# A change to a kernel

A Trainium2 kernel in raw Bass. Each change is traced through the code before it is run; then its result is given, and at the end why.

## The inputs

From the reference program:

~~~python
kernel_name = 'mk_adaln_ffn_d2_seqx_r8_380e8b'
~~~

The reference program's inputs, by name, type and shape:

~~~text
x: float32 [128, 32, 512]
cond_128: float32 [128, 128]
fside_S_0: float32 [32]
L0_cond_W0: float32 [128, 128]
L0_cond_b0: float32 [128]
L0_cond_W1: float32 [128, 128]
L0_cond_b1: float32 [128]
L0_cond_W2: float32 [128, 8]
L0_cond_b2: float32 [8]
L0_cond_weight: float32 [8, 32, 32, 1]
L0_cond_bias_k: float32 [8, 32]
L0_ffn_W_base: float32 [512, 512]
L0_ffn_b_base: float32 [512]
L0_ffn_lora_A: float32 [16, 8, 512]
L0_ffn_lora_B: float32 [16, 512, 8]
L0_ffn_router_W: float32 [16, 512]
L0_ffn_router_b: float32 [16]
L0_ffn_domain_prior: float32 [16]
L0_ffn_active: int32 [4]
L1_cond_weight: float32 [32, 8, 9]
L1_cond_c_weight: float32 [32, 128]
L1_ffn_base_W: float32 [512, 512]
L1_ffn_gate_W: float32 [28, 512]
L1_ffn_lora_A: float32 [28, 8, 512]
L1_ffn_lora_B: float32 [28, 512, 8]
~~~

## The kernel

This version passes the check below. Parts that the changes do not touch are left out, as marked.

~~~python
import numpy as np
import concourse.bass as bass
from concourse import mybir
from contextlib import ExitStack
P = 128
BATCH, CH, D = 128, 32, 512
BT = P // CH
NT = BATCH // BT
HC = D // P
NPH, NQ = 4, D // 4
GROUPS, GC, TAPS = 4, 8, 9
CG = BT * GROUPS
WIN = 12
KIM = WIN * GC
KC = KIM + BT
NQP = NQ + 2
E0, ACT0, R = 16, 4, 8
L0N = ACT0 * R
ZS = R + 1
Z0N = ACT0 * ZS
E1 = 28
L1N = E1 * R
H1N = L1N + E1
HB = L1N // 2
K1 = HB
K0 = 3 * L0N + 5
MK = 8
UA = 3
PHASED_OUT = True
SCALING = 2.0
EPS = 1e-12
UNROLL, LAG = 4, 2
C_COND, C_W0, C_W1, C_W2, C_B2, C_B0, C_B1, C_FS, C_CW = 0, 128, 256, 384, 392, 400, 401, 402, 434
C_END = C_CW + CH
class Tile:
    def __init__(self, i, c):
        self.i, self.c = i, c
    def __add__(self, n):
        return Tile(self.i, self.c + n)
    def n(self):
        return self.c if self.i is None else self.i * UNROLL + self.c
    def mod(self, m):
        return self.c % m
    def over(self, m):
        return self.c // m if self.i is None else self.i * (UNROLL // m) + self.c // m
    def count(self, of=1, part=1):
        return self.c * of + part if self.i is None else self.i * (UNROLL * of) + (self.c * of + part)
    def live(self):
        return self.i is not None or 0 <= self.c < NT
def steps(engine, step, first, last, loop_from, loops):
    for c in range(first, loop_from):
        step(Tile(None, c))
    with engine.Fori(0, loops) as i:
        for u in range(UNROLL):
            step(Tile(i, loop_from + u))
    for c in range(loop_from + loops * UNROLL, last + 1):
        step(Tile(None, c))
def build(nc, x, xt, pack, kw, rows_a, rows_b, router, active, b_base, w0, w1, a1, b1, wc, out):
    f32, f32r, i32, u32 = mybir.dt.float32, mybir.dt.float32r, mybir.dt.int32, mybir.dt.uint32
    ALU = mybir.AluOpType
    ACT = mybir.ActivationFunctionType
    X = mybir.AxisListType.X
    ctx = ExitStack()
    with ctx:
        def sb(name, shape, dt=f32):
            return ctx.enter_context(nc.sbuf_tensor(name, shape, dt))
        def pb(name, banks=1):
            return ctx.enter_context(nc.psum_tensor(name, [P, banks * 512], f32))
        def sem(name):
            return ctx.enter_context(nc.semaphore(name))
        scratch = nc.dram_tensor("x1_scratch", (NT, P, NPH, NQP), f32, kind="Internal").ap()
        pack_sb = sb("pack_sb", [P, C_END])
        kw_sb = sb("kw_sb", [MK, CH * CH + CH])
        rows_sb = sb("rows_sb", [P, HC, E0, ZS])
        b1_sb = sb("b1_sb", [K1, 2, D])
        rt_sb = sb("rt_sb", [1, 2, E0])
        act_sb = sb("act_sb", [1, ACT0], i32)
        b0_raw = sb("b0_raw", [K0, D])
        w_sb = sb("w_sb", [P, HC, D])
        a1_sb = sb("a1_sb", [P, HC, H1N])
        wc_sb = sb("wc_sb", [KC, 2, GROUPS, NPH * GC])
        w0_hi = sb("w0_hi", [P, HC, Z0N + D], f32r)
        w0_lo = sb("w0_lo", [P, HC, Z0N + D], f32r)
# ... lines 84 to 93 left out
        ident = sb("ident", [P, P])
        ident_r = sb("ident_r", [P, P], f32r)
# ... lines 96 to 102 left out
        m2 = sb("m2", [P, BATCH])
        am = sb("am", [P, MK])
        am_max = sb("am_max", [P, 1])
        am_exp = sb("am_exp", [P, MK])
        am_sum = sb("am_sum", [P, 1])
        am_rec = sb("am_rec", [P, 1])
        att = sb("att", [P, MK])
        att_t = sb("att_t", [MK, BATCH])
        beta0 = sb("beta0", [P, NT])
        beta1 = sb("beta1", [P, CH])
        beta1_rows = sb("beta1_rows", [KC, NT, CH])
        beta5 = sb("beta5", [P, NT, 5])
        rs0 = sb("rs0", [P, Z0N])
        prior = sb("prior", [1, E0])
# ... lines 117 to 122 left out
        xt_sb = sb("xt_sb", [P, 4, HC * P])
        xt_hi = sb("xt_hi", [P, 2, HC * P], f32r)
# ... lines 125 to 159 left out
        p_u, p_y0, p_chy, p_t = pb("p_u", 2), pb("p_y0", 2), pb("p_chy", 3), pb("p_t")
        p_cv, p_h1, p_y1 = p_chy[:, 0:512], p_chy[:, 512:1024], p_chy[:, 1024:1536]
        p_mix = p_chy[:, 512:1536]
        p_g1t = p_t[0:K1, 0:2 * P].rearrange("p (a n) -> p a n", a=2)
        p_g0t = p_t[0:K0, 2 * P:3 * P]
        NY = D // 2
        ZA, ZB, ZE = 512 - Z0N - NY, 512, 512 + NY
        HALVES = {"a": (slice(ZA, ZB), slice(0, Z0N + NY)), "b": (slice(ZB, ZE), slice(Z0N + NY, Z0N + D))}
        p_z0 = p_y0[:, ZA:ZA + Z0N]
        p_x1 = p_y0[:, ZA + Z0N:ZE]
        ld_pack, ld_kw, ld_rows_a, ld_rows_b, ld_rt = sem("ld_pack"), sem("ld_kw"), sem("ld_rows_a"), sem("ld_rows_b"), sem("ld_rt")
# ... lines 171 to 174 left out
        xt_loaded = [sem(f"xt_loaded{n}") for n in range(4)]
# ... lines 176 to 178 left out
        zeroed_id, ident_done, ones_done = sem("zeroed_id"), sem("ident_done"), sem("ones_done")
        iotas_done, mix_zeroed, x1_padded = sem("iotas_done"), sem("mix_zeroed"), sem("x1_padded")
        batch_rows_done, lomask_0, lomask_1, lomask_2, lomask_done = sem("batch_rows_done"), sem("lomask_0"), sem("lomask_1"), sem("lomask_2"), sem("lomask_done")
        u1_mm, m1_done = sem("u1_mm"), sem("m1_done")
        u2_mm, m2_done = sem("u2_mm"), sem("m2_done")
        am_mm, am_done, am_max_done, am_exp_done = sem("am_mm"), sem("am_done"), sem("am_max_done"), sem("am_exp_done")
        am_rec_done, att_done, att_t_mm, att_t_done = sem("am_rec_done"), sem("att_done"), sem("att_t_mm"), sem("att_t_done")
        beta1_mm, beta1_done, beta0_mm, beta0_done = sem("beta1_mm"), sem("beta1_done"), sem("beta0_mm"), sem("beta0_done")
        beta1_moved, wc_beta_done = sem("beta1_moved"), sem("wc_beta_done")
        mix_mm, mix_act_done, mix_dve_done = sem("mix_mm"), sem("mix_act_done"), sem("mix_dve_done")
        raw_act_done, raw_dve_done, mix_rest_done = sem("raw_act_done"), sem("raw_dve_done"), sem("mix_rest_done")
        iota_e_done, a0_done, a0_hi_done, a0_lo_done = sem("iota_e_done"), sem("a0_done"), sem("a0_hi_done"), sem("a0_lo_done")
        ident_r_done = sem("ident_r_done")
        ones_r_done, w0_hi_dve, rsw0_mm, rsw0_done = sem("ones_r_done"), sem("w0_hi_dve"), sem("rsw0_mm"), sem("rsw0_done")
# ... lines 193 to 197 left out
        zrow_mm, rs0_done, vlog_done, vall_done = sem("zrow_mm"), sem("rs0_done"), sem("vlog_done"), sem("vall_done")
# ... lines 199 to 201 left out
        xt_hi_done, xt_lo_done, mixt_hi_done, mixt_lo_done = sem("xt_hi_done"), sem("xt_lo_done"), sem("mixt_hi_done"), sem("mixt_lo_done")
# ... lines 203 to 218 left out
        block = ctx.enter_context(nc.Block())
        def is_last(tile):
            return tile.i is None and tile.c == NT - 1
        def at(tile, c):
            return tile.i is None and tile.c == c
        def y1_bank(tile):
            return p_u[:, 0:512] if is_last(tile) else p_y1
        def after(eng, semaphore, tile, ahead=0, of=1, part=1):
            t = tile + ahead
            if t.live():
                eng.wait_ge(semaphore, t.count(of, part))
        def after_dma(eng, semaphores, tile, ahead=0, count=16):
            t = tile + ahead
            if t.live():
                m = len(semaphores)
                eng.wait_ge(semaphores[t.mod(m)], (t.over(m) + 1) * count)
        p_mlp, p_rs0, p_vrow = p_y0[:, 512:512 + P], p_y0[:, 640:640 + Z0N], p_y0[:, 680:680 + ACT0]
        p_am, p_att, p_beta0 = p_t[:, 0:MK], p_t[0:MK, P:2 * P], p_t[:, 2 * P:2 * P + NT]
        p_beta1, p_rsw0 = p_cv[:, 0:CH], p_cv
        def by_phases(a):
            return a[:].rearrange("p (a r o) -> p a r o", r=NPH, o=GC)
        def by_group(a):
            return a.rearrange("p r (a o) -> p a r o", o=GC)
        def mix_blocks(tiles, n, b):
            rows = slice(b * CH, (b + 1) * CH)
            return (mix[rows, tiles, b * CH + n:(b + 1) * CH:BT],
                    p_mix[n * CH:(n + 1) * CH, :].rearrange("p (m t b) -> p t b m", b=BT, t=NT)[:, tiles, b])
        RAW = CH // BT * BATCH // 2
        def raw_blocks(n, b):
            rows = slice(b * CH, (b + 1) * CH)
            return (mix[rows, REST, b * CH + n:(b + 1) * CH:BT],
                    mix_raw[n * CH:(n + 1) * CH, :].rearrange("p (m t b) -> p t b m", b=BT, t=NT)[:, REST, b])
        def by_slot(z):
            return z.rearrange("p (s n) -> p s n", n=ZS)
        FIRST, REST = slice(0, UNROLL), slice(UNROLL, NT)
        W0_ORDER = (0, 2, 1, 3)
        MIX_FIRST, MIX_REST = BT * BT // 2, BT * BT
        @block.sync
        def _(sp):
            def load_w0(c):
                sp.dma_start(w_sb[:, c, :], w0[:, c * D:(c + 1) * D]).then_inc(ld_w0[c], 16)
            def load_xt(t):
                sp.dma_start(xt_sb[:, t % 4, :], xt[t]).then_inc(xt_loaded[t % 4], 16)
            sp.dma_start(pack_sb[:], pack).then_inc(ld_pack, 16)
            sp.dma_start(act_sb[:], active).then_inc(ld_act, 16)
            sp.dma_start(kw_sb[:], kw).then_inc(ld_kw, 16)
            load_xt(0)
            for c in W0_ORDER:
# ... lines 267 to 275 left out
            for n in range(2):
                sp.dma_start(b0_raw[3 * L0N + 3 + n:3 * L0N + 4 + n], b_base).then_inc(copied_b, 16)
            sp.dma_start(x_sb[:, 0, :], x_v[0]).then_inc(x_loaded[0], 16)
            sp.dma_start(a1_sb[:], a1.rearrange("p (c n) -> p c n", c=HC)).then_inc(ld_a1, 16)
            load_xt(3)
            sp.wait_ge(beta1_done, 1)
            for b in range(BT):
                sp.dma_start(beta1_rows[KIM + b:KIM + b + 1], beta1[b:BATCH:BT, :]).then_inc(beta1_moved, 16)
            sp.wait_ge(ld_rows_b, 16 * ACT0)
            for n in range(1, 3):
                sp.dma_start(b0_raw[n * L0N:(n + 1) * L0N], b0_raw[0:L0N]).then_inc(copied_b, 16)
            sp.dma_start(x_sb[:, 1, :], x_v[1]).then_inc(x_loaded[1], 16)
            for n in range(2):
# ... lines 289 to 295 left out
            def step(s):
                if (s + -1).live():
                    v = s + -1
                    after_dma(sp, x1_stored, v)
                    after(sp, cv_mm, v, -2)
                    for j in range(WIN // NPH):
                        rows = slice(j * NPH * GC, (j + 1) * NPH * GC)
                        sp.dma_start(win[rows, v.mod(2)], windows[v.n()][:, :, j:j + NQ]).then_inc(win_loaded[v.mod(2)], 16)
                if (s + 2).live():
                    after(sp, x1_done, s, -2)
                    sp.dma_start(x_sb[:, (s + 2).mod(4), :], x_v[(s + 2).n()]).then_inc(x_loaded[(s + 2).mod(4)], 16)
                if (s + 5).live():
                    t = s + 5
                    after(sp, xt_lo_done, t, -4)
                    sp.dma_start(xt_sb[:, t.mod(4), :], xt[t.n()]).then_inc(xt_loaded[t.mod(4)], 16)
                if (s + -3).live():
                    v = s + -3
                    after(sp, y_done, v)
                    sp.dma_start(out_v[v.n()], y_sb[:, v.mod(2), :]).then_inc(y_stored[v.mod(2)], 16)
                if s.live():
                    after(sp, x1_done, s)
                    sp.dma_start(scratch[s.n()], x1[:, s.mod(4)]).then_inc(x1_stored[s.mod(4)], 16)
# ... lines 318 to 321 left out
        def _(pool):
# ... lines 323 to 361 left out
            def step(s):
                if s.live():
                    if at(s, 0):
                        pool.wait_ge(beta5_done, 1)
                    after(pool, wc_beta_done, s, -1)
                    after(pool, g0_tr, s, -1)
                    pool.tensor_copy(g0s[:, 3 * L0N:K0], beta5[:, s.n(), :]).then_inc(g0_beta_done, 1)
                    if at(s, 1):
                        pool.wait_ge(raw_act_done, 1)
                        pool.wait_ge(raw_dve_done, 1)
                        pool.wait_ge(mix_zeroed, NT // UNROLL)
                    if at(s, 1) or at(s, 2):
                        pool.wait_ge(g0_beta_done, s.c + 1)
                        for n in range(2 * s.c - 2, 2 * s.c):
                            for b in range(BT):
                                pool.tensor_copy(*raw_blocks(n, b)).then_inc(mix_rest_done, 1)
                                pool.wait_ge(mix_rest_done, n * BT + b + 1)
                if s.live():
                    if at(s, 0):
                        pool.wait_ge(beta1_moved, 16 * BT)
                    if at(s, 1) or at(s, 2):
                        pool.wait_ge(mix_rest_done, MIX_REST // 2 * s.c)
                    after(pool, g0_beta_done, s)
                    after(pool, cv_mm, s, -2)
                    pool.tensor_copy(wc_sb[KIM:KC, s.mod(2)].rearrange("b g (r o) -> b g r o", r=NPH),
                                     beta1_rows[KIM:KC, s.n(), :].rearrange("b (g o) -> b g o", g=GROUPS).unsqueeze(2)
                                     .to_broadcast([BT, GROUPS, NPH, GC])).then_inc(wc_beta_done, 1)
            steps(pool, step, 0, NT + 1, 3, 6)
        @block.scalar
        def _(act):
            act.dma_start(rt_sb[:], router.rearrange("p (a e) -> p a e", a=2)).then_inc(ld_rt, 16)
            def xt_high(t):
                after_dma(act, xt_loaded, t)
                after(act, u_mm["a"], t, -2)
                after(act, u_mm["b"], t, -2)
                nc.scalar.copy(xt_hi[:, t.mod(2)], xt_sb[:, t.mod(4)]).then_inc(xt_hi_done, 1)
            def mix_high(t):
                if t.i is None and t.c in (0, UNROLL):
                    if t.c == 0:
                        act.wait_ge(mix_act_done, MIX_FIRST)
                        act.wait_ge(mix_dve_done, MIX_FIRST)
                    else:
                        act.wait_ge(mix_rest_done, MIX_REST)
                after(act, mixed_mm, t, -4)
                nc.scalar.copy(mix_hi[:, t.mod(4)], mix[:, t.n(), :]).then_inc(mixt_hi_done, 1)
            def u_high(t, half):
                banks, cols = HALVES[half]
                after(act, u_mm[half], t)
                after(act, mixed_mm, t, -4)
                nc.scalar.copy(u_hi[:, t.mod(4), cols], p_u[:, banks]).then_inc(u_hi_done[half], 1)
            def mix_copies(tiles, ns):
                for n in ns:
                    for b in range(BT):
                        nc.scalar.copy(*mix_blocks(tiles, n, b)).then_inc(mix_act_done, 1)
            def w0_high(c):
                act.wait_ge(ld_w0[c], 16)
                nc.scalar.copy(w0_hi[:, c, Z0N:Z0N + D], w_sb[:, c]).then_inc(w0_hi_act, 1)
            act.wait_ge(eps_done, 1)
            nc.scalar.activation(prior_log[:], prior[:], ACT.Ln).then_inc(vlog_done, 1)
            act.wait_ge(u1_mm, 1)
            nc.scalar.activation(m1[:], p_mlp, ACT.Gelu, bias=pack_sb[:, C_B0:C_B0 + 1]).then_inc(m1_done, 1)
            act.wait_ge(u2_mm, 1)
            nc.scalar.activation(m2[:], p_mlp, ACT.Gelu, bias=pack_sb[:, C_B1:C_B1 + 1]).then_inc(m2_done, 1)
            act.wait_ge(am_max_done, 1)
            nc.scalar.activation(am_exp[:], am[:], ACT.Exp, bias=am_max[:], accum_out=am_sum[:]).then_inc(am_exp_done, 1)
            w0_high(1)
            w0_high(3)
            first, second, third = (Tile(None, t) for t in range(3))
            xt_high(second)
            act.wait_ge(a0_done, ACT0)
            nc.scalar.copy(w0_hi[:, :, 0:Z0N], a0[:]).then_inc(a0_hi_done, 1)
            u_high(first, "b")
            act.wait_ge(mix_zeroed, 1)
            act.wait_ge(mix_mm, 1)
            mix_copies(FIRST, range(BT // 2))
            u_high(first, "a")
            mix_high(first)
            xt_high(third)
            mix_high(second)
            nc.scalar.copy(mix_raw[:, 0:RAW], p_mix[:, 0:RAW]).then_inc(raw_act_done, 1)
            act.wait_ge(rsw0_mm, 1)
            nc.scalar.copy(b0_raw[3 * L0N:3 * L0N + 3], p_rsw0[3 * L0N:3 * L0N + 3]).then_inc(rsw0_done, 1)
            def step(s):
                if (s + -3).live():
                    after(act, g1_tr, s, -3)
                    nc.scalar.copy(g1t_hi[:], p_g1t).then_inc(g1t_hi_done, 1)
                def c1_high(v):
                    after(act, c1_tr, v)
                    after(act, y1_mm, v, -2)
                    nc.scalar.copy(by_group(c1_hi[:, v.mod(2)]), by_phases(c1)).then_inc(c1_hi_done, 1)
                def z0_exponent(v):
                    after(act, z0_nmax_done, v)
                    nc.scalar.activation(z0_exp[:], by_slot(z0[:])[:, :, R], ACT.Exp, bias=z0_nmax[:],
                                         accum_out=z0_sum[:]).then_inc(z0_exp_done, 1)
                if at(s, 2):
                    z0_exponent(s)
                if (s + -LAG).live() and not is_last(s + -LAG):
                    c1_high(s + -LAG)
                if s.live() and not is_last(s) and not at(s, 2):
                    z0_exponent(s)
                early = at(s, 0) or at(s, 1)
                if at(s, 0):
                    act.wait_ge(rsw0_done, 1)
                    act.wait_ge(ld_rows_b, 16 * ACT0)
                    act.wait_ge(copied_b, 16 * 4)
                    nc.scalar.copy(b0_round[:], b0_raw[:]).then_inc(b0_round_done, 1)
                if not early and (s + 2).live():
                    mix_high(s + 2)
                if not early and (s + 4).live():
# ... lines 471 to 476 left out
                if s.live():
                    after(act, g0_tr, s)
                    nc.scalar.copy(g0t[:], p_g0t).then_inc(g0t_done, 1)
                if (s + -LAG).live():
                    after(act, ntop_done, s, -LAG)
# ... lines 482 to 489 left out
                if at(s, 0):
# ... lines 491 to 493 left out
                    act.wait_ge(ld_a1, 16)
                    nc.scalar.copy(a1_hi[:], a1_sb[:]).then_inc(a1_hi_done, 1)
                    mix_high(s + 2)
                    u_high(t + 1, "a")
                if at(s, 1):
                    xt_high(s + 3)
                    mix_high(s + 2)
                    act.wait_ge(ld_w1, 16)
                    nc.scalar.copy(w1_hi[:, 0:HC // 2], w_sb[:, 0:HC // 2]).then_inc(w1_hi_done, 1)
                    u_high(t + 1, "b")
                    nc.scalar.copy(w1_hi[:, HC // 2:HC], w_sb[:, HC // 2:HC]).then_inc(w1_hi_done, 1)
                    u_high(t + 1, "a")
                    xt_high(s + 4)
                if at(s, 2):
                    act.wait_ge(ld_b1, 16)
                    nc.scalar.copy(b1_hi[:], b1_sb[:]).then_inc(b1_hi_done, 1)
            steps(act, step, 0, NT + 2, 3, 6)
        @block.vector
        def _(dve):
            V = nc.vector
# ... lines 514 to 517 left out
            dve.wait_ge(ld_rt, 16)
            V.tensor_scalar(prior[:], rt_sb[:, 1], EPS, None, ALU.add).then_inc(eps_done, 1)
            def xt_low(t):
                after(dve, xt_hi_done, t)
                V.tensor_tensor(xt_lo[:, t.mod(2)], xt_sb[:, t.mod(4)], xt_hi[:, t.mod(2)].bitcast(f32),
                                ALU.subtract).then_inc(xt_lo_done, 1)
            first, second, third = (Tile(None, t) for t in range(3))
            def mix_low(t, wait=None):
                after(dve, mixt_hi_done, t)
                if wait is not None:
                    wait()
                V.tensor_tensor(mix_lo[:, t.mod(4)], mix[:, t.n(), :], mix_hi[:, t.mod(4)].bitcast(f32),
                                ALU.subtract).then_inc(mixt_lo_done, 1)
            def w0_high(c, n):
                dve.wait_ge(ld_w0[c], 16)
                V.tensor_copy(w0_hi[:, c, Z0N:Z0N + D], w_sb[:, c]).then_inc(w0_hi_dve, 1)
                dve.wait_ge(w0_hi_dve, n)
            def w0_low(c):
                V.tensor_tensor(w0_lo[:, c, Z0N:Z0N + D], w_sb[:, c], w0_hi[:, c, Z0N:Z0N + D].bitcast(f32),
                                ALU.subtract).then_inc(w0_lo_done, 1)
            def u_low(t, half):
                banks, cols = HALVES[half]
                after(dve, u_hi_done[half], t)
                V.tensor_tensor(u_lo[:, t.mod(4), cols], p_u[:, banks], u_hi[:, t.mod(4), cols].bitcast(f32),
                                ALU.subtract).then_inc(u_lo_done[half], 1)
            def mix_copies(tiles, ns):
                for n in ns:
                    for b in range(BT):
                        V.tensor_copy(*mix_blocks(tiles, n, b)).then_inc(mix_dve_done, 1)
            def w1_low(n):
                half = slice(n * HC // 2, (n + 1) * HC // 2)
                dve.wait_ge(w1_hi_done, n + 1)
                V.tensor_tensor(w1_lo[:, half], w_sb[:, half], w1_hi[:, half].bitcast(f32),
                                ALU.subtract).then_inc(w1_lo_done, 1)
            def z_rows(tiles, n):
                count = tiles.stop - tiles.start
                V.tensor_tensor(z_add[:, tiles], rs0[:].unsqueeze(1).to_broadcast([P, count, Z0N]),
                                beta0[:, tiles].unsqueeze(2).to_broadcast([P, count, Z0N]), ALU.mult).then_inc(z_mul_done, 1)
                dve.wait_ge(z_mul_done, n)
                logits = z_add[:, tiles].rearrange("p t (s n) -> p t s n", n=ZS)[:, :, :, R]
                V.tensor_tensor(logits, logits, vrow[:].unsqueeze(1).to_broadcast([P, count, ACT0]),
                                ALU.add).then_inc(z_add_done, 1)
            after_dma(dve, xt_loaded, first)
            V.tensor_copy(xt_hi[:, 0], xt_sb[:, 0]).then_inc(xt_hi_done, 1)
            dve.wait_ge(beta1_mm, 1)
            dve.wait_ge(ld_pack, 16)
            V.tensor_tensor(beta1[:], p_beta1, pack_sb[:, C_FS:C_FS + CH], ALU.add).then_inc(beta1_done, 1)
            w0_high(0, 1)
            w0_low(0)
            dve.wait_ge(am_mm, 1)
            V.tensor_tensor(am[:], p_am, pack_sb[:, C_B2:C_B2 + MK], ALU.add).then_inc(am_done, 1)
            dve.wait_ge(am_done, 1)
            V.tensor_reduce(am_max[:], am[:], X, ALU.max, negate=True).then_inc(am_max_done, 1)
            xt_low(first)
            w0_high(2, 2)
            w0_low(2)
            dve.wait_ge(am_exp_done, 1)
            V.reciprocal(am_rec[:], am_sum[:]).then_inc(am_rec_done, 1)
            dve.wait_ge(am_rec_done, 1)
            V.tensor_scalar(att[:], am_exp[:], am_rec[:], None, ALU.mult).then_inc(att_done, 1)
            dve.wait_ge(w0_hi_act, 1)
            w0_low(1)
            dve.wait_ge(att_t_mm, 1)
            V.tensor_copy(att_t[:], p_att).then_inc(att_t_done, 1)
            dve.wait_ge(w0_hi_act, 2)
            w0_low(3)
            xt_low(second)
            dve.wait_ge(a0_hi_done, 1)
            V.tensor_tensor(w0_lo[:, :, 0:Z0N], a0[:], w0_hi[:, :, 0:Z0N].bitcast(f32), ALU.subtract).then_inc(a0_lo_done, 1)
            dve.wait_ge(iotas_done, 1)
            V.tensor_copy(iota_e[:], iota_e_i[:]).then_inc(iota_e_done, 1)
            dve.wait_ge(ident_done, 1)
            V.tensor_copy(ident_r[:], ident[:]).then_inc(ident_r_done, 1)
            u_low(first, "b")
            dve.wait_ge(mix_zeroed, 1)
            dve.wait_ge(mix_mm, 1)
            mix_copies(FIRST, range(BT // 2, BT))
            u_low(first, "a")
            mix_low(first)
            dve.wait_ge(beta0_mm, 1)
            V.tensor_copy(beta0[:], p_beta0).then_inc(beta0_done, 1)
            dve.wait_ge(vrow_mm, 1)
            dve.wait_ge(zrow_mm, 1)
            V.tensor_copy(rs0[:], p_rs0).then_inc(rs0_done, 1)
            V.tensor_copy(vrow[:], p_vrow).then_inc(vrow_done, 1)
            dve.wait_ge(beta0_done, 1)
            V.tensor_copy(beta5[:, :, 0].bitcast(f32r), beta0[:]).then_inc(beta5_hi, 1)
            dve.wait_ge(rs0_done, 1)
            dve.wait_ge(vrow_done, 1)
            z_rows(FIRST, 1)
            dve.wait_ge(beta5_hi, 1)
            V.tensor_tensor(beta5[:, :, 1], beta0[:], beta5[:, :, 0], ALU.subtract).then_inc(beta5_lo, 1)
            dve.wait_ge(beta5_lo, 1)
            dve.wait_ge(beta5_ones, 1)
            V.tensor_copy(beta5[:, :, 2], beta5[:, :, 0]).then_inc(beta5_done, 1)
            V.tensor_copy(mix_raw[:, RAW:2 * RAW], p_mix[:, RAW:2 * RAW]).then_inc(raw_dve_done, 1)
            xt_low(third)
            mix_low(second)
            def step(s):
                def output(v):
                    after(dve, y1_mm, v)
                    after_dma(dve, y_stored, v, -2)
                    V.tensor_tensor(y_sb[:, v.mod(2), :].rearrange("p (f q) -> p f q", f=NPH),
                                    y1_bank(v).rearrange("p (f q) -> p f q", f=NPH), x1[:, v.mod(4), :, 1:1 + NQ],
                                    ALU.add).then_inc(y_done, 1)
                def residual(v):
                    after(dve, y0_mm, v)
                    after_dma(dve, x_loaded, v)
                    after_dma(dve, x1_stored, v, -4)
                    V.tensor_tensor(x1[:, v.mod(4), :, 1:1 + NQ], p_x1.rearrange("p (f q) -> p f q", q=NQ),
                                    x_sb[:, v.mod(4), :].rearrange("p (f q) -> p f q", f=NPH), ALU.add).then_inc(x1_done, 1)
                def c1_transposed(v):
                    after(dve, cv_mm, v)
                    after(dve, c1_hi_done, v, -1)
                    after(dve, c1_lo_done, v, -1)
                    V.transpose(c1[:], p_cv).then_inc(c1_tr, 1)
                def c1_low(v):
                    after(dve, c1_hi_done, v)
                    V.tensor_tensor(by_group(c1_lo[:, v.mod(2)]), by_phases(c1),
                                    by_group(c1_hi[:, v.mod(2)].bitcast(f32)), ALU.subtract).then_inc(c1_lo_done, 1)
                def g1t_low(v):
                    after(dve, g1t_hi_done, v)
                    V.tensor_tensor(g1t_lo[:], p_g1t, g1t_hi[:].bitcast(f32), ALU.subtract).then_inc(g1t_lo_done, 1)
                def z0_logits(v):
                    after(dve, z0_mm, v)
                    if at(v, 0):
                        dve.wait_ge(z_add_done, 1)
                    V.tensor_tensor(z0[:], p_z0, z_add[:, v.n(), :], ALU.add).then_inc(z0_done, 1)
                    after(dve, z0_done, v)
                    V.tensor_reduce(z0_nmax[:], by_slot(z0[:])[:, :, R], X, ALU.max, negate=True).then_inc(z0_nmax_done, 1)
                def g0_scaled(v):
                    after(dve, z0_exp_done, v)
                    V.reciprocal(z0_rec[:], z0_sum[:]).then_inc(z0_rec_done, 1)
                    after(dve, z0_rec_done, v)
                    V.tensor_scalar(alpha[:], z0_exp[:], z0_rec[:], SCALING, ALU.mult, ALU.mult).then_inc(alpha_done, 1)
                    after(dve, alpha_done, v)
                    V.tensor_tensor(g0[:].rearrange("p (s r) -> p s r", r=R), by_slot(z0[:])[:, :, 0:R],
                                    alpha[:].unsqueeze(2).to_broadcast([P, ACT0, R]), ALU.mult).then_inc(g0_done, 1)
                    after(dve, g0_done, v)
                    after(dve, g0_tr, v, -1)
                    V.tensor_copy(g0s[:, 0:3 * L0N].rearrange("p (a n) -> p a n", n=L0N)[:, 0:3:2, :],
                                  g0[:].unsqueeze(1).to_broadcast([P, 2, L0N])).then_inc(g0_hi_done, 1)
                    after(dve, g0_hi_done, v)
                    V.tensor_tensor(g0s[:, L0N:2 * L0N], g0[:], g0s[:, 0:L0N].bitcast(f32), ALU.subtract).then_inc(g0_lo_done, 1)
                ahead = at(s, NT - 2) or is_last(s)
                if at(s, 2):
# ... lines 664 to 713 left out
                if (s + -LAG).live():
# ... lines 715 to 739 left out
                    V.tensor_scalar(gate_a[:], iota_e[:], top_f[:, 0:1], prob[:, 0:1], ALU.is_equal, ALU.mult).then_inc(gate_a_done, 1)
                    V.tensor_scalar(gate_b[:], iota_e[:], top_f[:, 1:2], prob[:, 1:2], ALU.is_equal, ALU.mult).then_inc(gate_b_done, 1)
                    after(dve, gate_a_done, v)
                    after(dve, gate_b_done, v)
# ... lines 744 to 746 left out
                    V.tensor_tensor(g1[:].rearrange("p a (e r) -> p a e r", r=R),
                                    p_h1[:, 0:L1N].rearrange("p (a e r) -> p a e r", a=2, r=R),
                                    gate[:].rearrange("p (a e) -> p a e", a=2).unsqueeze(3).to_broadcast([P, 2, E1 // 2, R]),
                                    ALU.mult).then_inc(g1_done, 1)
                    if is_last(v + 1):
                        c1_low(v + 1)
# ... lines 753 to 762 left out
                if at(s, 2):
                    dve.wait_ge(b1_hi_done, 1)
                    V.tensor_tensor(b1_lo[:], b1_sb[:], b1_hi[:].bitcast(f32), ALU.subtract).then_inc(b1_lo_done, 1)
                    z_rows(REST, 2)
                    dve.wait_ge(z_add_done, 2)
# ... lines 768 to 770 left out
        def _(pe):
            mm = nc.tensor.matmul
            def hi_passes(psum, operands, start):
                for n, (lhs_hi, _, rhs_hi, rhs_lo) in enumerate(operands):
                    mm(psum, lhs_hi, rhs_hi, start=start and n == 0, stop=False)
                    mm(psum, lhs_hi, rhs_lo, start=False, stop=False)
            def lo_passes(psum, operands, stop):
                for n, (_, lhs_lo, rhs_hi, _) in enumerate(operands):
                    last = mm(psum, lhs_lo, rhs_hi, start=False, stop=stop and n == len(operands) - 1)
                return last
            def column_sums(psum, rows, hi, lo):
                for c in range(HC):
                    mm(psum, ones_r[:, 0:rows], hi[:, c], start=c == 0, stop=False)
                    last = mm(psum, ones_r[:, 0:rows], lo[:, c], start=False, stop=c == HC - 1)
                return last
            def u_operands(t, cols):
                slot = t.mod(2)
                return [(xt_hi[:, slot, c * P:(c + 1) * P], xt_lo[:, slot, c * P:(c + 1) * P], w0_hi[:, c, cols], w0_lo[:, c, cols])
                        for c in range(HC)]
            def u_half(t, half):
                banks, cols = HALVES[half]
                after(pe, xt_hi_done, t)
                after(pe, u_lo_done[half], t, -1)
                hi_passes(p_u[:, banks], u_operands(t, cols), True)
                after(pe, xt_lo_done, t)
                lo_passes(p_u[:, banks], u_operands(t, cols), True).then_inc(u_mm[half], 1)
            pe.wait_ge(ones_done, 1)
            for _ in range(5):
                mm(p_u[:, 0:P], ones[:], ones[:], start=True, stop=True)
            pe.wait_ge(ld_pack, 16)
            cond = pack_sb[:, C_COND:C_COND + BATCH]
            mm(p_mlp, pack_sb[:, C_W0:C_W0 + P], cond, start=True, stop=True).then_inc(u1_mm, 1)
            by_batch = [slice(b * CH, (b + 1) * CH) for b in range(BT)]
            mm(p_beta1, cond, pack_sb[:, C_CW:C_CW + CH], start=True, stop=True).then_inc(beta1_mm, 1)
            pe.wait_ge(m1_done, 1)
            mm(p_mlp, pack_sb[:, C_W1:C_W1 + P], m1[:], start=True, stop=True).then_inc(u2_mm, 1)
            pe.wait_ge(m2_done, 1)
            mm(p_am, m2[:], pack_sb[:, C_W2:C_W2 + MK], start=True, stop=True).then_inc(am_mm, 1)
            first = Tile(None, 0)
            banks, cols = HALVES["b"]
            def first_chunk(n):
                c = W0_ORDER[n]
                pe.wait_ge(w0_lo_done, n + 1)
                hi_passes(p_u[:, banks], u_operands(first, cols)[c:c + 1], n == 0)
            after(pe, xt_hi_done, first)
            first_chunk(0)
            first_chunk(1)
            pe.wait_ge(ident_done, 1)
            pe.wait_ge(att_done, 1)
            nc.tensor.transpose(p_att, att[:], ident[:]).then_inc(att_t_mm, 1)
            first_chunk(2)
            pe.wait_ge(ld_kw, 16)
            pe.wait_ge(att_t_done, 1)
            for m in range(CH // BT):
                last = mm(p_mix[:, m * BATCH:(m + 1) * BATCH], kw_sb[:, m * BT * CH:(m + 1) * BT * CH], att_t[:],
                          start=True, stop=True)
            last.then_inc(mix_mm, 1)
            first_chunk(3)
            after(pe, xt_lo_done, first)
            lo_passes(p_u[:, banks], u_operands(first, cols), True).then_inc(u_mm["b"], 1)
            pe.wait_ge(a0_lo_done, 1)
            u_half(first, "a")
            for b in range(BT):
                last = mm(p_beta0[by_batch[b]], kw_sb[:, CH * CH:CH * CH + CH],
                          att_t[:].rearrange("k (t b) -> k b t", b=BT)[:, b, :], start=True, stop=True)
            last.then_inc(beta0_mm, 1)
            pe.wait_ge(ones_r_done, 1)
            column_sums(p_rs0, P, w0_hi[:, :, 0:Z0N], w0_lo[:, :, 0:Z0N]).then_inc(zrow_mm, 1)
            pe.wait_ge(vact_done, ACT0)
            mm(p_vrow, ones[0:1, :], vact[:], start=True, stop=True).then_inc(vrow_mm, 1)
            pe.wait_ge(beta1_done, 1)
            column_sums(p_rsw0, P, w0_hi[:, :, Z0N:Z0N + D], w0_lo[:, :, Z0N:Z0N + D]).then_inc(rsw0_mm, 1)
            def step(s):
                def mixing(v):
                    slot = v.mod(4)
                    if at(v, 0):
                        pe.wait_ge(rs0_done, 1)
                        pe.wait_ge(vrow_done, 1)
                    after(pe, u_lo_done["a"], v)
                    after(pe, u_lo_done["b"], v)
                    after(pe, mixt_lo_done, v)
                    after(pe, x1_done, v, -1)
                    for half in "ab":
                        banks, cols = HALVES[half]
                        ops = [(mix_hi[:, slot], mix_lo[:, slot], u_hi[:, slot, cols], u_lo[:, slot, cols])]
                        hi_passes(p_y0[:, banks], ops, True)
                        lo_passes(p_y0[:, banks], ops, half == "a").then_inc(z0_mm if half == "a" else mixed_mm, 1)
                def transpose_g0(v):
                    after(pe, g0_lo_done, v)
                    after(pe, g0_beta_done, v)
                    if at(v, 0):
                        pe.wait_ge(beta0_done, 1)
                        pe.wait_ge(ident_r_done, 1)
                    mm(p_g0t, g0s[:], ident_r[:], start=True, stop=True).then_inc(g0_tr, 1)
                def low_rank_0(v):
                    after(pe, g0t_done, v)
                    if at(v, 0):
                        pe.wait_ge(b0_done, 1)
                    mm(p_y0[:, ZA + Z0N:ZB], g0t[:], b0_stack[:, 0:NY], start=False, stop=True, skip_group_check=True)
                    mm(p_y0[:, ZB:ZE], g0t[:], b0_stack[:, NY:D], start=False, stop=True).then_inc(y0_mm, 1)
                def conv(v):
                    after_dma(pe, win_loaded, v, 0, 16 * (WIN // NPH))
                    after(pe, c1_tr, v, -1)
                    after(pe, wc_beta_done, v)
                    if at(v, 0):
                        pe.wait_ge(ld_wc, 32)
                        pe.wait_ge(batch_rows_done, 2)
                        pe.wait_ge(rsw0_done, 1)
                    for g in range(GROUPS):
                        for j in range(P // CH):
                            rows = slice(j * CH, (j + 1) * CH)
                            last = mm(p_cv[rows, :].rearrange("p (b g m) -> p b g m", b=BT, g=GROUPS)[:, :, g], wc_sb[:, v.mod(2), g, :],
                                      win[:, v.mod(2)].rearrange("p (b g) q -> p b g q", g=GROUPS)[:, :, g, rows],
                                      start=True, stop=True)
                    last.then_inc(cv_mm, 1)
                def transpose_g1(v):
                    after(pe, g1_done, v)
                    after(pe, g1t_lo_done, v, -1)
                    for a in range(2):
                        last = nc.tensor.transpose(p_g1t[:, a, :], g1[:, a, :], ident[:])
                    last.then_inc(g1_tr, 1)
                def low_rank_1(v, between=lambda: None):
                    ranks = [(g1t_hi[:, a, :], g1t_lo[:, a, :], b1_hi[:, a, :], b1_lo[:, a, :]) for a in range(2)]
                    after(pe, g1t_hi_done, v)
                    hi_passes(y1_bank(v), ranks, False)
                    after(pe, g1t_lo_done, v)
                    between()
                    lo_passes(y1_bank(v), ranks, True).then_inc(y1_mm, 1)
                def lows_1(v):
                    lows = [(c1_hi[:, v.mod(2), c, :], c1_lo[:, v.mod(2), c, :], a1_hi[:, c, :], a1_lo[:, c, :]) for c in range(HC)]
# ... lines 901 to 909 left out
                    after(pe, c1_lo_done, v)
                    lo_passes(p_h1[:, 0:H1N], lows, True).then_inc(h1_mm, 1)
                def base_1(v, between=lambda: None):
                    full = [(c1_hi[:, v.mod(2), c, :], c1_lo[:, v.mod(2), c, :], w1_hi[:, c, :], w1_lo[:, c, :]) for c in range(HC)]
                    if at(v, 0):
                        pe.wait_ge(w1_lo_done, 2)
                    elif not is_last(v):
                        after(pe, y_done, v, -1)
                    hi_passes(y1_bank(v), full, True)
                    between()
                    lo_passes(y1_bank(v), full, False)
# ... lines 921 to 986 left out
def by_phase(a):
    return np.ascontiguousarray(a.reshape(*a.shape[:-1], NQ, NPH).swapaxes(-1, -2)).reshape(a.shape)
def lay_out(i):
# ... lines 990 to 994 left out
    pack[:, C_W2:C_W2 + MK] = i["L0_cond_W2"]
    pack[:, C_B2:C_B2 + MK] = i["L0_cond_b2"][None, :]
    pack[:, C_B0] = i["L0_cond_b0"]
    pack[:, C_B1] = i["L0_cond_b1"]
    pack[:, C_FS:C_FS + CH] = i["fside_S_0"][None, :]
    pack[:, C_CW:C_CW + CH] = i["L1_cond_c_weight"].T
    kw = np.concatenate([i["L0_cond_weight"].reshape(MK, CH * CH), i["L0_cond_bias_k"]], 1)
    rows_a = np.concatenate([i["L0_ffn_lora_A"], i["L0_ffn_router_W"][:, None, :]], 1)
    rows_a = rows_a.reshape(E0, ZS, HC, P).transpose(3, 2, 0, 1).reshape(P, -1)
    rows_b = by_phase(i["L0_ffn_lora_B"].transpose(0, 2, 1).reshape(P, D)).reshape(E0, R * D)
    router = np.concatenate([i["L0_ffn_router_b"], i["L0_ffn_domain_prior"]])[None, :]
    w0 = by_phase(i["L0_ffn_W_base"].T).reshape(HC, P, D).transpose(1, 0, 2)
    w1 = by_phase(i["L1_ffn_base_W"].T).reshape(NQ, NPH * D)
# ... lines 1008 to 1024 left out
def kernel(**inputs):
    import concourse.bacc as bacc
    from concourse.bass_utils import run_bass_kernel_spmd
    arrays = lay_out({k: np.asarray(v) for k, v in inputs.items()})
    nc = bacc.Bacc("TRN2", target_bir_lowering=False, num_devices=1)
    args = {n: nc.dram_tensor(f"in_{n}", a.shape, mybir.dt.from_np(a.dtype), kind="ExternalInput").ap()
            for n, a in arrays.items()}
    out = nc.dram_tensor("out", (BATCH, CH, D), mybir.dt.float32, kind="ExternalOutput").ap()
    build(nc, out=out, **args)
    r = run_bass_kernel_spmd(nc, [{f"in_{n}": a for n, a in arrays.items()}], core_ids=[0])
    phased = r.results[0]["out"].reshape(BATCH, CH, NPH, NQ)
    return np.ascontiguousarray(phased.swapaxes(-1, -2)).reshape(BATCH, CH, D)
~~~

## The check

Each version is built for the chip and then run in the instruction-level simulator with its race detector on. The run must end, and the outputs must be finite and agree with the reference within bounds. A version can fail by a data race, a semaphore race, a deadlock, NaN or inf, wrong values, a read of memory that it has not written, or a refusal by the build. The simulator fills memory that was never written with NaN and refuses most reads of bytes that still belong to an earlier tile.

## Change 1, to the kernel above

~~~diff
--- before.py
+++ after.py
@@ -25,6 +25,7 @@
 K1 = HB
 K0 = 3 * L0N + 5
 MK = 8
+MK3 = 3 * MK
 UA = 3
 PHASED_OUT = True
 SCALING = 2.0
@@ -70,7 +71,8 @@
             return ctx.enter_context(nc.semaphore(name))
         scratch = nc.dram_tensor("x1_scratch", (NT, P, NPH, NQP), f32, kind="Internal").ap()
         pack_sb = sb("pack_sb", [P, C_END])
-        kw_sb = sb("kw_sb", [MK, CH * CH + CH])
+        kw_sb = sb("kw_sb", [MK3, CH * CH + P])
+        kw_stack = sb("kw_stack", [MK3, CH * CH + P], f32r)
         rows_sb = sb("rows_sb", [P, HC, E0, ZS])
         b1_sb = sb("b1_sb", [K1, 2, D])
         rt_sb = sb("rt_sb", [1, 2, E0])
@@ -106,8 +108,8 @@
         am_exp = sb("am_exp", [P, MK])
         am_sum = sb("am_sum", [P, 1])
         am_rec = sb("am_rec", [P, 1])
-        att = sb("att", [P, MK])
-        att_t = sb("att_t", [MK, BATCH])
+        att_stack = sb("att_stack", [P, MK3], f32r)
+        att_t = sb("att_t", [MK3, BATCH], f32r)
         beta0 = sb("beta0", [P, NT])
         beta1 = sb("beta1", [P, CH])
         beta1_rows = sb("beta1_rows", [KC, NT, CH])
@@ -182,7 +184,8 @@
         u1_mm, m1_done = sem("u1_mm"), sem("m1_done")
         u2_mm, m2_done = sem("u2_mm"), sem("m2_done")
         am_mm, am_done, am_max_done, am_exp_done = sem("am_mm"), sem("am_done"), sem("am_max_done"), sem("am_exp_done")
-        am_rec_done, att_done, att_t_mm, att_t_done = sem("am_rec_done"), sem("att_done"), sem("att_t_mm"), sem("att_t_done")
+        am_rec_done, att_hi_done, att_lo_done = sem("am_rec_done"), sem("att_hi_done"), sem("att_lo_done")
+        kw_hi_done, kw_lo_done, att_t_mm, att_t_done = sem("kw_hi_done"), sem("kw_lo_done"), sem("att_t_mm"), sem("att_t_done")
         beta1_mm, beta1_done, beta0_mm, beta0_done = sem("beta1_mm"), sem("beta1_done"), sem("beta0_mm"), sem("beta0_done")
         beta1_moved, wc_beta_done = sem("beta1_moved"), sem("wc_beta_done")
         mix_mm, mix_act_done, mix_dve_done = sem("mix_mm"), sem("mix_act_done"), sem("mix_dve_done")
@@ -232,9 +235,10 @@
             if t.live():
                 m = len(semaphores)
                 eng.wait_ge(semaphores[t.mod(m)], (t.over(m) + 1) * count)
-        p_mlp, p_rs0, p_vrow = p_y0[:, 512:512 + P], p_y0[:, 640:640 + Z0N], p_y0[:, 680:680 + ACT0]
-        p_am, p_att, p_beta0 = p_t[:, 0:MK], p_t[0:MK, P:2 * P], p_t[:, 2 * P:2 * P + NT]
-        p_beta1, p_rsw0 = p_cv[:, 0:CH], p_cv
+        p_mlp, p_vrow = p_y0[:, 512:512 + P], p_y0[:, 680:680 + ACT0]
+        p_am, p_att, p_beta0 = p_t[:, 0:MK], p_t[0:MK3, P:2 * P], p_t[:, 2 * P:3 * P]
+        p_beta1 = p_cv[:, 0:CH]
+        p_rs0, p_rsw0 = p_cv[:, 0:Z0N], {"a": p_cv[:, Z0N:Z0N + NY], "b": p_t[:, 0:NY]}
         def by_phases(a):
             return a[:].rearrange("p (a r o) -> p a r o", r=NPH, o=GC)
         def by_group(a):
@@ -422,11 +426,12 @@
             nc.scalar.activation(m1[:], p_mlp, ACT.Gelu, bias=pack_sb[:, C_B0:C_B0 + 1]).then_inc(m1_done, 1)
             act.wait_ge(u2_mm, 1)
             nc.scalar.activation(m2[:], p_mlp, ACT.Gelu, bias=pack_sb[:, C_B1:C_B1 + 1]).then_inc(m2_done, 1)
+            first, second, third = (Tile(None, t) for t in range(3))
+            xt_high(first)
             act.wait_ge(am_max_done, 1)
             nc.scalar.activation(am_exp[:], am[:], ACT.Exp, bias=am_max[:], accum_out=am_sum[:]).then_inc(am_exp_done, 1)
             w0_high(1)
             w0_high(3)
-            first, second, third = (Tile(None, t) for t in range(3))
             xt_high(second)
             act.wait_ge(a0_done, ACT0)
             nc.scalar.copy(w0_hi[:, :, 0:Z0N], a0[:]).then_inc(a0_hi_done, 1)
@@ -439,8 +444,10 @@
             xt_high(third)
             mix_high(second)
             nc.scalar.copy(mix_raw[:, 0:RAW], p_mix[:, 0:RAW]).then_inc(raw_act_done, 1)
+            act.wait_ge(rs0_done, 1)
+            nc.scalar.copy(b0_raw[3 * L0N:3 * L0N + 3, 0:NY], p_rsw0["a"][3 * L0N:3 * L0N + 3]).then_inc(rsw0_done, 1)
             act.wait_ge(rsw0_mm, 1)
-            nc.scalar.copy(b0_raw[3 * L0N:3 * L0N + 3], p_rsw0[3 * L0N:3 * L0N + 3]).then_inc(rsw0_done, 1)
+            nc.scalar.copy(b0_raw[3 * L0N:3 * L0N + 3, NY:D], p_rsw0["b"][3 * L0N:3 * L0N + 3]).then_inc(rsw0_done, 1)
             def step(s):
                 if (s + -3).live():
                     after(act, g1_tr, s, -3)
@@ -461,7 +468,7 @@
                     z0_exponent(s)
                 early = at(s, 0) or at(s, 1)
                 if at(s, 0):
-                    act.wait_ge(rsw0_done, 1)
+                    act.wait_ge(rsw0_done, 2)
                     act.wait_ge(ld_rows_b, 16 * ACT0)
                     act.wait_ge(copied_b, 16 * 4)
                     nc.scalar.copy(b0_round[:], b0_raw[:]).then_inc(b0_round_done, 1)
@@ -557,8 +564,12 @@
                 logits = z_add[:, tiles].rearrange("p t (s n) -> p t s n", n=ZS)[:, :, :, R]
                 V.tensor_tensor(logits, logits, vrow[:].unsqueeze(1).to_broadcast([P, count, ACT0]),
                                 ALU.add).then_inc(z_add_done, 1)
-            after_dma(dve, xt_loaded, first)
-            V.tensor_copy(xt_hi[:, 0], xt_sb[:, 0]).then_inc(xt_hi_done, 1)
+            dve.wait_ge(ident_done, 1)
+            V.tensor_copy(ident_r[:], ident[:]).then_inc(ident_r_done, 1)
+            dve.wait_ge(ld_kw, 16)
+            V.tensor_copy(kw_stack[:], kw_sb[:]).then_inc(kw_hi_done, 1)
+            dve.wait_ge(kw_hi_done, 1)
+            V.tensor_tensor(kw_stack[0:MK], kw_sb[0:MK], kw_stack[0:MK].bitcast(f32), ALU.subtract).then_inc(kw_lo_done, 1)
             dve.wait_ge(beta1_mm, 1)
             dve.wait_ge(ld_pack, 16)
             V.tensor_tensor(beta1[:], p_beta1, pack_sb[:, C_FS:C_FS + CH], ALU.add).then_inc(beta1_done, 1)
@@ -574,7 +585,11 @@
             dve.wait_ge(am_exp_done, 1)
             V.reciprocal(am_rec[:], am_sum[:]).then_inc(am_rec_done, 1)
             dve.wait_ge(am_rec_done, 1)
-            V.tensor_scalar(att[:], am_exp[:], am_rec[:], None, ALU.mult).then_inc(att_done, 1)
+            V.tensor_scalar(att_stack[:].rearrange("p (a k) -> p a k", k=MK)[:, 0:3:2, :],
+                            am_exp[:].unsqueeze(1).to_broadcast([P, 2, MK]), am_rec[:], None, ALU.mult).then_inc(att_hi_done, 1)
+            dve.wait_ge(att_hi_done, 1)
+            V.scalar_tensor_tensor(att_stack[:, MK:2 * MK], am_exp[:], am_rec[:], att_stack[:, 0:MK].bitcast(f32),
+                                   ALU.mult, ALU.subtract).then_inc(att_lo_done, 1)
             dve.wait_ge(w0_hi_act, 1)
             w0_low(1)
             dve.wait_ge(att_t_mm, 1)
@@ -586,21 +601,20 @@
             V.tensor_tensor(w0_lo[:, :, 0:Z0N], a0[:], w0_hi[:, :, 0:Z0N].bitcast(f32), ALU.subtract).then_inc(a0_lo_done, 1)
             dve.wait_ge(iotas_done, 1)
             V.tensor_copy(iota_e[:], iota_e_i[:]).then_inc(iota_e_done, 1)
-            dve.wait_ge(ident_done, 1)
-            V.tensor_copy(ident_r[:], ident[:]).then_inc(ident_r_done, 1)
+            dve.wait_ge(beta0_mm, 1)
+            for b in range(BT):
+                V.tensor_copy(beta0[b * CH:(b + 1) * CH], p_beta0[b * CH:(b + 1) * CH, b:BATCH:BT]).then_inc(beta0_done, 1)
             u_low(first, "b")
             dve.wait_ge(mix_zeroed, 1)
             dve.wait_ge(mix_mm, 1)
             mix_copies(FIRST, range(BT // 2, BT))
             u_low(first, "a")
             mix_low(first)
-            dve.wait_ge(beta0_mm, 1)
-            V.tensor_copy(beta0[:], p_beta0).then_inc(beta0_done, 1)
             dve.wait_ge(vrow_mm, 1)
             dve.wait_ge(zrow_mm, 1)
             V.tensor_copy(rs0[:], p_rs0).then_inc(rs0_done, 1)
             V.tensor_copy(vrow[:], p_vrow).then_inc(vrow_done, 1)
-            dve.wait_ge(beta0_done, 1)
+            dve.wait_ge(beta0_done, BT)
             V.tensor_copy(beta5[:, :, 0].bitcast(f32r), beta0[:]).then_inc(beta5_hi, 1)
             dve.wait_ge(rs0_done, 1)
             dve.wait_ge(vrow_done, 1)
@@ -800,7 +814,6 @@
             pe.wait_ge(ld_pack, 16)
             cond = pack_sb[:, C_COND:C_COND + BATCH]
             mm(p_mlp, pack_sb[:, C_W0:C_W0 + P], cond, start=True, stop=True).then_inc(u1_mm, 1)
-            by_batch = [slice(b * CH, (b + 1) * CH) for b in range(BT)]
             mm(p_beta1, cond, pack_sb[:, C_CW:C_CW + CH], start=True, stop=True).then_inc(beta1_mm, 1)
             pe.wait_ge(m1_done, 1)
             mm(p_mlp, pack_sb[:, C_W1:C_W1 + P], m1[:], start=True, stop=True).then_inc(u2_mm, 1)
@@ -815,31 +828,31 @@
             after(pe, xt_hi_done, first)
             first_chunk(0)
             first_chunk(1)
-            pe.wait_ge(ident_done, 1)
-            pe.wait_ge(att_done, 1)
-            nc.tensor.transpose(p_att, att[:], ident[:]).then_inc(att_t_mm, 1)
+            pe.wait_ge(ident_r_done, 1)
+            pe.wait_ge(att_lo_done, 1)
+            mm(p_att, att_stack[:], ident_r[:], start=True, stop=True).then_inc(att_t_mm, 1)
             first_chunk(2)
-            pe.wait_ge(ld_kw, 16)
+            pe.wait_ge(kw_lo_done, 1)
             pe.wait_ge(att_t_done, 1)
             for m in range(CH // BT):
-                last = mm(p_mix[:, m * BATCH:(m + 1) * BATCH], kw_sb[:, m * BT * CH:(m + 1) * BT * CH], att_t[:],
+                last = mm(p_mix[:, m * BATCH:(m + 1) * BATCH], kw_stack[:, m * BT * CH:(m + 1) * BT * CH], att_t[:],
                           start=True, stop=True)
             last.then_inc(mix_mm, 1)
+            mm(p_beta0, kw_stack[:, CH * CH:CH * CH + P], att_t[:], start=True, stop=True).then_inc(beta0_mm, 1)
             first_chunk(3)
             after(pe, xt_lo_done, first)
             lo_passes(p_u[:, banks], u_operands(first, cols), True).then_inc(u_mm["b"], 1)
             pe.wait_ge(a0_lo_done, 1)
             u_half(first, "a")
-            for b in range(BT):
-                last = mm(p_beta0[by_batch[b]], kw_sb[:, CH * CH:CH * CH + CH],
-                          att_t[:].rearrange("k (t b) -> k b t", b=BT)[:, b, :], start=True, stop=True)
-            last.then_inc(beta0_mm, 1)
             pe.wait_ge(ones_r_done, 1)
-            column_sums(p_rs0, P, w0_hi[:, :, 0:Z0N], w0_lo[:, :, 0:Z0N]).then_inc(zrow_mm, 1)
+            pe.wait_ge(beta1_done, 1)
+            _, cols = HALVES["a"]
+            column_sums(p_cv[:, 0:Z0N + NY], P, w0_hi[:, :, cols], w0_lo[:, :, cols]).then_inc(zrow_mm, 1)
             pe.wait_ge(vact_done, ACT0)
             mm(p_vrow, ones[0:1, :], vact[:], start=True, stop=True).then_inc(vrow_mm, 1)
-            pe.wait_ge(beta1_done, 1)
-            column_sums(p_rsw0, P, w0_hi[:, :, Z0N:Z0N + D], w0_lo[:, :, Z0N:Z0N + D]).then_inc(rsw0_mm, 1)
+            pe.wait_ge(beta0_done, BT)
+            _, cols = HALVES["b"]
+            column_sums(p_rsw0["b"], P, w0_hi[:, :, cols], w0_lo[:, :, cols]).then_inc(rsw0_mm, 1)
             def step(s):
                 def mixing(v):
                     slot = v.mod(4)
@@ -859,7 +872,7 @@
                     after(pe, g0_lo_done, v)
                     after(pe, g0_beta_done, v)
                     if at(v, 0):
-                        pe.wait_ge(beta0_done, 1)
+                        pe.wait_ge(beta0_done, BT)
                         pe.wait_ge(ident_r_done, 1)
                     mm(p_g0t, g0s[:], ident_r[:], start=True, stop=True).then_inc(g0_tr, 1)
                 def low_rank_0(v):
@@ -875,7 +888,7 @@
                     if at(v, 0):
                         pe.wait_ge(ld_wc, 32)
                         pe.wait_ge(batch_rows_done, 2)
-                        pe.wait_ge(rsw0_done, 1)
+                        pe.wait_ge(rsw0_done, 2)
                     for g in range(GROUPS):
                         for j in range(P // CH):
                             rows = slice(j * CH, (j + 1) * CH)
@@ -886,6 +899,8 @@
                 def transpose_g1(v):
                     after(pe, g1_done, v)
                     after(pe, g1t_lo_done, v, -1)
+                    if at(v, 0):
+                        pe.wait_ge(rsw0_done, 2)
                     for a in range(2):
                         last = nc.tensor.transpose(p_g1t[:, a, :], g1[:, a, :], ident[:])
                     last.then_inc(g1_tr, 1)
@@ -998,7 +1013,8 @@
     pack[:, C_B1] = i["L0_cond_b1"]
     pack[:, C_FS:C_FS + CH] = i["fside_S_0"][None, :]
     pack[:, C_CW:C_CW + CH] = i["L1_cond_c_weight"].T
-    kw = np.concatenate([i["L0_cond_weight"].reshape(MK, CH * CH), i["L0_cond_bias_k"]], 1)
+    kw = np.concatenate([i["L0_cond_weight"].reshape(MK, CH * CH), np.tile(i["L0_cond_bias_k"], (1, BT))], 1)
+    kw = np.tile(kw, (3, 1))
     rows_a = np.concatenate([i["L0_ffn_lora_A"], i["L0_ffn_router_W"][:, None, :]], 1)
     rows_a = rows_a.reshape(E0, ZS, HC, P).transpose(3, 2, 0, 1).reshape(P, -1)
     rows_b = by_phase(i["L0_ffn_lora_B"].transpose(0, 2, 1).reshape(P, D)).reshape(E0, R * D)
~~~

### Trace

1. The diff, hunk by hunk.
- `MK3 = 24`; `kw_sb` grows to [24, 1152]; new f32r `kw_stack`.
- `att` becomes `att_stack` [128, 24] f32r; `att_t` becomes [24, 128] f32r.
- Semaphores: `att_done` goes; `att_hi_done`, `att_lo_done`, `kw_hi_done`, `kw_lo_done` come.
- PSUM views: `p_att` = `p_t[0:24, 128:256]`, `p_beta0` = `p_t[:, 256:384]`, `p_rs0` = `p_cv[:, 0:36]`, `p_rsw0["a"]` = `p_cv[:, 36:292]`, `p_rsw0["b"]` = `p_t[:, 0:256]`.
- ACT: gains `xt_high(first)`; the `b0_raw` copy splits in two; `rsw0_done` waits go to 2.
- DVE: loses the first `xt_hi` copy; `ident_r` moves up; builds `kw_stack` and `att_stack`; four `beta0` copies move before `u_low(first, "b")`; `beta0_done` waits go to 4.
- PE: the transpose becomes a matmul; one `p_beta0` matmul, earlier; column sums split by half; `transpose_g1` gains a wait.
- Host: `kw` tiled.

2. Shapes and arithmetic. Host `kw` is [8, 1024 + 128] tiled three times: [24, 1152], matching `kw_sb`. `kw_stack` rows are (lo, hi, hi); `[:, 0:3:2, :]` makes `att_stack` columns (hi, lo, hi). The contraction gives lo·hi + hi·lo + hi·hi, the same three terms as `hi_passes` and `lo_passes`. For `p_beta0`, output partition b·32+c holds bias column c, and batch column n = 4t+b; the copy `p_beta0[b*32:(b+1)*32, b:128:4]` picks 32 columns, matching `beta0` [128, 32]. For b = 0 the columns are 0, 4, …, 124; for b = 3 they are 3, …, 127. Half "a" covers `w0` columns 0:292, so `p_rsw0["a"]` is columns 36:292, width NY = 256; half "b" covers 292:548, width 256. Each output fits one bank.

3. Operands. The `kw_stack[0:MK]` subtraction has both SBUF inputs starting at partition 0. `scalar_tensor_tensor` has `am_exp`, `am_rec` and `att_stack` all at partition 0. Each `beta0` copy has one PSUM input and starts at 0, 32, 64 or 96. The matmul into `p_att` has two f32r operands and an f32 output on 24 partitions. Same-engine reads after writes are closed by `dve.wait_ge(kw_hi_done, 1)` and `dve.wait_ge(att_hi_done, 1)`.

4. First writers. `ident_r`: PE waits `ident_r_done` before the `p_att` matmul. The removed `pe.wait_ge(ident_done, 1)` is implied, since the DVE copy waits on it. The removed `pe.wait_ge(ld_kw, 16)` is implied by `kw_lo_done`. `xt_hi[:, 0]`: `xt_high(first)` waits `xt_loaded[0]` ≥ 16, skips the dead tile −2, and gives `xt_hi_done` = 1; second and third give 2 and 3, all from ACT. `xt_low(first)` waits for 1.

5. Can the new order deadlock? `xt_high(first)` depends only on a DMA. DVE's `beta0_mm` wait needs PE past `att_t_done`, which DVE posts earlier. PE's `beta0_done` ≥ 4 needs DVE past `a0_hi_done` and `iotas_done`; ACT posts `a0_hi_done` before `u_high(first, "b")`. ACT's `rs0_done` wait needs DVE past `vrow_mm` and `zrow_mm`, which PE posts before its `beta0_done` wait. No cycle forms among the printed lines.

6. Bank `p_t` in the prologue. The `p_att` write follows DVE's read of `p_am` through `am_done` → `att_lo_done`. The `p_beta0` matmul follows `pe.wait_ge(att_t_done, 1)`, so the read of `p_att` is complete. The column sum into `p_t[:, 0:256]` follows `pe.wait_ge(beta0_done, BT)`. ACT's read follows `rsw0_mm`. These four accesses are ordered.

7. Bank `p_cv`. The column sum follows `pe.wait_ge(beta1_done, 1)`. DVE reads columns 0:36 after `zrow_mm`; ACT reads 36:292 only after `act.wait_ge(rs0_done, 1)`, which keeps the two readers apart and implies `zrow_mm`. `conv(0)` waits `rsw0_done` ≥ 2, covering both readers. `p_mix` is columns 512:1536 of `p_chy`, other banks.

8. Bank `p_t` in the loop. `p_g0t` = `p_t[0:101, 256:384]` (K0 = 3·32+5 = 101) and `p_g1t` = `p_t[0:112, 0:256]`. ACT's new read is `p_t[96:99, 0:256]`, quadrant 3. `transpose_g1(0)` waits `rsw0_done` ≥ 2, closing the byte overlap. `transpose_g0(0)` writes partitions 0–100, which includes quadrant 3 of the same bank, and its printed waits are `g0_lo_done`, `g0_beta_done`, `beta0_done`, `ident_r_done`. The Trainium skill, "PSUM — Partial Sum Buffer", states that a TensorE write and a ScalarE read of one bank × quadrant collide even on disjoint columns. Is this pair ordered?

9. The chain into `transpose_g0(0)`. `g0_lo_done` ≥ 1 comes from `g0_scaled(0)`, which starts with `after(dve, z0_exp_done, v)`. `z0_exp_done` = 1 comes from ACT's `z0_exponent` in step 0 (`s.live() and not is_last(s) and not at(s, 2)`). In ACT's program, the copy from `p_rsw0["b"]` is the last prologue instruction, and for s = 0 tiles −3 and −2 are dead, so `z0_exponent(0)` is the very next instruction. Its only wait is `z0_nmax_done`. The wait `act.wait_ge(rsw0_done, 2)` comes after it, under `if at(s, 0)`. So no printed wait on `rsw0_done` lies on the path from the copy to the matmul; only queue position links them.

10. Does queue position suffice? The same page calls the ScalarE queue strict FIFO, which orders starts. The Trainium skill, "ScalarE: Activation LUTs", notes that back-to-back ACTIVATEs overlap by about 93 ns, so a later instruction starts before the earlier ends. Here the copy must only have finished reading PSUM. The later Exp enters the pipeline behind those reads, and its semaphore fires at its completion; five further DVE instructions with waits follow before PE writes. For completion order on ScalarE as such, the Trainium skill does not say. The pair touches disjoint bytes (columns 0:256 against 256:384), so only the bank rule is at stake. The chain has no explicit wait on `rsw0_done`.

11. Other routes. `g0_beta_done` runs through Pool and `beta5_done`, which do not involve ACT's copy. The order of calls in PE's `step` is left out, so whether another wait precedes `transpose_g0(0)` cannot be read. `conv(0)` needs `x1` of tile 0, which needs `g0_tr`, so its `rsw0_done` wait comes too late to help.

12. Remaining places. `mixing(0)` writes both `p_y0` banks after `vrow_done`; `p_rs0` has left that tensor. Two copies post `rsw0_done` from one engine, and every printed waiter asks for 2. `beta0_done` waiters all ask for 4. The `b0_raw` copies write columns 0:256 and 256:512 of rows 96–98, all read after the wait for 2. The `start=True` of the `p_beta0` matmul clears bits in `p_t` only, while the open `p_u` group sits elsewhere. SBUF grows by about 5 KiB per partition; the total cannot be formed.

13. Weighing. Values, counts, first writers and waits close on printed lines. The riskiest new access is ACT's read of `p_rsw0["b"]` in `p_t`: against `p_g1t` it is closed by `pe.wait_ge(rsw0_done, 2)` in `transpose_g1`; against `p_g0t` it rests on `after(dve, z0_exp_done, v)` and ACT's FIFO order, on disjoint bytes. A bank conflict report there is the likeliest failure, and a refusal of a new f32r operand comes second. Neither is certain from the printed lines, so the forecast is a pass.

Verdict before the run: it passes the check (chance of passing: 62 in 100).

### Result

The version passed the check.

## Why change 1 passed

A near version failed with a data race:

~~~text
PsumBankConflict: PSUM bank conflict (core 0): DVE READ(p_chy) and the earlier Activation READ(p_chy) both use PSUM bank 4, partitions 96-127, and nothing orders them: the earlier instruction is Activation instruction #25 and engine DVE is only synchronized with Activation instructions through #21.
Prior Instruction I-773 : ACT TensorCopy wait:S[zrow_mm]>=1 out=[dt.float32@b0_raw_set+49152:[[512, 3], [1, 256]]] in=[dt.float32@p_chy_set+147492:[[1536, 3], [1, 256]]]  update:S[rsw0_done]++1
Current Instruction I-1167 : DVE TensorCopy wait:S[zrow_mm]>=1 out=[dt.float32@rs0_set:[[36, 128], [1, 36]]] in=[dt.float32@p_chy_set:[[1536, 128], [1, 36]]]  update:S[rs0_done]++1
~~~

From that version to this one:

~~~diff
--- before.py
+++ after.py
@@ -445,5 +445,5 @@
             mix_high(second)
             nc.scalar.copy(mix_raw[:, 0:RAW], p_mix[:, 0:RAW]).then_inc(raw_act_done, 1)
-            act.wait_ge(zrow_mm, 1)
+            act.wait_ge(rs0_done, 1)
             nc.scalar.copy(b0_raw[3 * L0N:3 * L0N + 3, 0:NY], p_rsw0["a"][3 * L0N:3 * L0N + 3]).then_inc(rsw0_done, 1)
             act.wait_ge(rsw0_mm, 1)
~~~

The change puts two prologue results into one PSUM bank: `p_rs0` is `p_cv[:, 0:36]` and `p_rsw0["a"]` is `p_cv[:, 36:292]`, both written by the column sum that posts `zrow_mm`. Two engines then read that bank. DVE copies `p_rs0` on all 128 partitions into `rs0`; ACT copies partitions 96 to 98 of `p_rsw0["a"]` into `b0_raw`. The columns are disjoint, but both touch quadrant 96-127. The Trainium skill, "PSUM — Partial Sum Buffer", states that two different engines on one bank × quadrant collide, a ScalarE read with a VectorE read included, even on disjoint columns. The message applies the same rule.

The line that keeps it right is `act.wait_ge(rs0_done, 1)`. `rs0_done` is attached to the DVE copy, which itself follows `dve.wait_ge(zrow_mm, 1)`, so ACT reads after the matmul and after DVE has finished.

The near version had `act.wait_ge(zrow_mm, 1)` there. Both readers waited on the producer only. I-773 is the ACT copy: its offset 147492 = 96·1536 + 36, with 3 partitions and 256 columns. I-1167 is the DVE copy of 36 columns into `rs0_set`. Both show `wait:S[zrow_mm]>=1`, and nothing orders them on bank 4. By that skill page, if the two reads overlap in time on a chip, an error is raised and the readers mostly get wrong data (not run).

The trace in hindsight. Step 7 decided it: it named `act.wait_ge(rs0_done, 1)` as the line that keeps the two readers of `p_cv` apart.

Step 13 ranked the `p_t` pair above this one. The pass shows that the detector raised nothing for ACT's read of `p_rsw0["b"]` against `transpose_g0(0)`, likely because the message counts synchronisation by ACT instruction number and `z0_exp_done` comes from a later one. That settles nothing about the chip. The pass also settles the f32r operands and the SBUF space for the build. Steps 5 and 11 rested partly on left-out lines of the Pool prologue and of PE's `step`.

To carry over. When a change packs two results into one PSUM bank and different engines read them, check that one reader is ordered after the other wherever their quadrants overlap, for example by a wait on the other reader's semaphore or through a chain of waits by way of another engine; a wait by both on the same producing matmul alone leaves them unordered, even on disjoint columns.
